# A change to a kernel

A Trainium2 kernel in raw Bass. Each change is traced through the code before it is run; then its result is given, and at the end why.

## The inputs

From the reference program:

~~~python
kernel_name = 'mk_conv_attn_hybrid_d2_conv_nhwc768_r2_c5be90'
~~~

The reference program's inputs, by name, type and shape:

~~~text
x: float32 [4, 32, 32, 384]
L0_conv_in_proj_w: float32 [384, 384]
L0_conv_conv_w: float32 [192, 1, 3, 3]
L0_conv_conv_b: float32 [192]
L0_conv_x_proj_w: float32 [4, 56, 192]
L0_conv_dt_projs_w: float32 [4, 192, 24]
L0_conv_dt_projs_b: float32 [4, 192]
L0_conv_A_logs: float32 [768, 16]
L0_conv_Ds: float32 [768]
L0_conv_out_norm_g: float32 [192]
L0_conv_out_norm_b: float32 [192]
L0_conv_out_proj_w: float32 [384, 192]
L1_attn_w_qkv: float32 [384, 1152]
L1_attn_b_qkv: float32 [1152]
L1_attn_w_proj: float32 [384, 384]
L1_attn_b_proj: float32 [384]
L1_ffn_router_w: float32 [384, 8]
L1_ffn_w1: float32 [8, 384, 1536]
L1_ffn_b1: float32 [8, 1536]
L1_ffn_w2: float32 [8, 1536, 384]
L1_ffn_b2: float32 [8, 384]
~~~

## The kernel

This version passes the check below. Parts that the changes do not touch are left out, as marked.

~~~python
from contextlib import ExitStack
import concourse.bass as bass
from concourse import mybir
ALU = mybir.AluOpType
ACT = mybir.ActivationFunctionType
AX = mybir.AxisListType
F32 = mybir.dt.float32
BF16 = mybir.dt.bfloat16
U32 = mybir.dt.uint32
B, HW, C, DI, N, R, K = 4, 32, 384, 192, 16, 24, 4
S = HW * HW
T = B * S
P = 128
CT = C // P
H2 = P // 2
J = DI // H2
NP = B // 2
NQ = NP * 2 * J
OJ = 2 * J
PART = 3
DR = 2 * R
SR = 2 * N
BR = PART * SR
UN = 2 * N
HALF = S // 2
DELTA_AT = (8, 9, 11, 12)
POOL_AT = 12
DT_AT = 4
ACT_AT = (5, 6, 7, 10)
RING = 4
LAG = 3
PADW = HW + 2
TAPS, PE_TAPS = 9, 5
NT = T // P
TB = S // P
NH = 12
HD = C // NH
E, M = 8, 1536
MT = M // P
CAP = T // E
CPT = CAP // P
GRP = 32
A_LOG_MAX = 84.0
DROPPED = 100000.0
class Count:
    def __init__(self, eng, sem):
        self.eng, self.sem, self.base, self.n, self.loop, self.per = eng, sem, 0, 0, None, 0
    def enter(self, i, per):
        self.base, self.n, self.loop, self.per = self.base + self.n, 0, i, per
    def leave(self, trips):
        assert self.n == self.per, (self.n, self.per)
        self.base, self.n, self.loop = self.base + self.per * trips, 0, None
    def step(self, ins):
        ins.then_inc(self.sem, 1)
        self.n += 1
        v = self.base + self.n
        return v if self.loop is None else self.loop * self.per + v
    def link(self, ins):
        self.eng.wait_ge(self.sem, self.step(ins))
class Region:
    def __init__(self, arena, start, end):
        self.arena, self.at, self.end = arena, start, end
    def take(self, *dims, dtype=F32, rows=P):
        n = 1
        for d in dims:
            n *= d
        cols = n // 2 if dtype == BF16 else n
        assert self.at + cols <= self.end, (self.at, cols, self.end)
        v = self.arena[0:rows, self.at:self.at + cols]
        self.at += cols
        if dtype != F32:
            v = v.bitcast(dtype)
        if len(dims) > 1:
            names = [f"d{i}" for i in range(len(dims))]
            v = v.rearrange(f"p ({' '.join(names)}) -> p {' '.join(names)}", **dict(zip(names[1:], dims[1:])))
        return v
def hybrid_block_kernel(nc, a, out):
    with ExitStack() as ctx:
        def sem(name):
            return ctx.enter_context(nc.semaphore(name))
        z_dram = nc.dram_tensor("z_scratch", (NP, P, J, S), F32, kind="Internal").ap()
        slot_in = nc.dram_tensor("slot_in", (E * CAP, C), F32, kind="Internal").ap()
        slot_out = nc.dram_tensor("slot_out", (E * CAP, C), F32, kind="Internal").ap()
        COLS = 53200
        arena = ctx.enter_context(nc.sbuf_tensor("arena", [P, COLS], F32))
        ALWAYS = 3700
        XY = ALWAYS + NQ * S
        BCD = XY + 16 * S
        always = Region(arena, 0, ALWAYS)
        ident, ones = always.take(P), always.take(P)
        eps_col = always.take(1)
        a_neg = always.take(OJ, 2, N)
# ... lines 93 to 98 left out
        dt_w = always.take(OJ, 2, P)
        xy = Region(arena, ALWAYS, XY).take(NQ, S)
        rb = Region(arena, XY, BCD)
        bc = rb.take(2 * NP, 2, 2, S, dtype=BF16)
        dts = rb.take(2 * NP, 2, S)
        ra = Region(arena, XY, BCD)
        xt = ra.take(2, CT, S)
# ... lines 106 to 109 left out
        rw = Region(arena, BCD, COLS - CPT * C)
        z_sb, xpad, conv_diag = rw.take(J, S), rw.take(J, PADW, PADW), rw.take(J, PE_TAPS, P)
        tap_sum = rw.take(2, S)
        xproj_w = rw.take(K, J, P)
        parts = rw.take(2, PART, S, dtype=BF16)
        rest = rw.take(2, S)
        zeros = Region(arena, COLS - CPT * C, COLS).take(CPT * C)
        rs = Region(arena, BCD, COLS - CPT * C)
        t_abs, t_w = rs.take(S), rs.take(S)
        dlt, dux, decay = rs.take(2, S), rs.take(2, S), rs.take(RING, S)
        hst, c_sb = rs.take(RING, S), rs.take(RING, S)
        wdt_cur = rs.take(2, P)
        tok = Region(arena, XY, BCD).take(NT, C)
        R4 = XY + NT * C
# ... lines 124 to 155 left out
        ps = ctx.enter_context(nc.psum_tensor("ps", [P, 8, 512], F32))
        def pair_of_banks(b):
            return ps[:, b:b + 2, :].rearrange("p b c -> p (b c)")
        SLOT3 = [pair_of_banks(b) for b in (0, 2, 4)]
        B_PS = [pair_of_banks(0), pair_of_banks(2)]
        C_PS, Y_PS = pair_of_banks(4), pair_of_banks(6)
        TAIL_T2 = (0, 1)
        ld_c, ld_x, z_st = sem("ld_consts"), [sem("ld_x0"), sem("ld_x1")], [sem("z_stored0"), sem("z_stored1")]
        pool_set, dve_c, act_c = sem("pool_set"), sem("dve_chain"), sem("act_chain")
# ... lines 165 to 167 left out
        xp_ok, hi_ok, mid_ok, split_ok, dts_ok = (sem(n) for n in ("xproj_filled", "split_hi", "split_mid", "split_steps", "dt_rows_copied"))
        conv_ok = sem("taps_added")
        bc_st = [sem("bc_placed0"), sem("bc_placed1")]
        wdt_ok, dt_ok, dtev_ok, lost_ok, ln_ok = (sem(n) for n in ("dt_weights", "dt_filled", "dt_evacuated", "lost_part", "ln_ready"))
        d_ok, du_ok, pd_ok = sem("delta_ready"), sem("delta_x_ready"), sem("delta_uncorrected")
        u_ok, w_ok = sem("u_ready"), sem("w_ready")
        b_ok, c_ok, c_free, dec_ok = (sem(n) for n in ("b_spread", "c_spread", "c_copied", "decay_ready"))
        p1_ok, sc_ok, p2_ok, ya_ok, yev_ok = (sem(n) for n in ("input_ready", "scanned", "readout_ready", "y_added", "y_evacuated"))
        ld4, ld_t, ld_z, yt_ok, mean_ok, yc_ok, sq_ok, var_ok, yn_ok, af_ok, yg_ok, op_ok, ta_ok = (sem(n) for n in (
            "ld_w4", "ld_tokens", "ld_z", "yt_ready", "mean_filled", "centred", "squared", "var_filled", "normed",
# ... lines 178 to 189 left out
        xt_ok, xtc_ok, h_ok, hg_ok, o_ok, ob_ok, og_ok, yo_st = (sem(n) for n in (
            "slots_turned", "slots_turned_copied", "h_filled", "h_gelu", "o_filled", "o_biased", "o_gelu", "slots_stored"))
        gath, fin_ok, out_st = [sem(f"gathered{g}") for g in range(NT // 4)], sem("final_ready"), sem("out_stored")
        CONSTS = [
# ... lines 194 to 196 left out
            (conv_w, "conv_w"), (gn_sel, "gn_sel"), (gn_back[0:GRP], "gn_back"), (xproj_w, "xproj_w"),
        ]
        LD_C = 16 * len(CONSTS)
        PLACED = 16 * 2 * PART
        block = ctx.enter_context(nc.Block())
        def settled(eng):
            eng.sem_inc(passed, 1)
        @block.sync
        def _(sp):
            for s in (*z_st, *bc_st, yo_st):
                sp.sem_inc(s, 1)
            for r in range(2):
                sp.dma_start(xt[:, r], a["xT"][r]).then_inc(ld_x[r], 16)
            for dst, name in CONSTS:
                sp.dma_start(dst, a[name]).then_inc(ld_c, 16)
            sp.wait_ge(pool_set, 3)
            for e in range(E):
                sp.dma_start(slot_in[e * CAP:(e + 1) * CAP].rearrange("(p i) c -> p (i c)", i=CPT), zeros).then_inc(zero_st, 16)
            def store_z(p):
                for r in range(2):
                    sp.wait_ge(ev_free, 3 + p * 9 + (3 * r + 3))
                    lo = H2 * (1 - r)
                    sp.dma_start(z_dram[p, H2 * r:H2 * r + H2], z_sb[lo:lo + H2]).then_inc(z_st[r], 16)
# ... lines 220 to 225 left out
            with nc.sync.Fori(0, NP) as p:
                for k in range(K):
                    o, dr = k % 2, k // 2
                    sp.wait_ge(split_ok, p * (2 * K) + (4 + 2 * k + 2))
                    for part in range(PART):
                        for m in range(2):
                            sp.dma_start(bc[part * SR:part * SR + SR, p * 2 + o, dr, m, :],
                                         parts[H2 + m * SR:H2 + m * SR + SR, k % 2, part]).then_inc(bc_st[k % 2], 16)
            sp.wait_ge(yev_ok, NQ)
            sp.wait_ge(du_ok, 2 * NQ)
            for r in range(2):
                sp.wait_ge(z_st[r], 1 + 16 * NP)
            sp.dma_start(w_out, a["w_out"]).then_inc(ld4, 16)
            sp.dma_start(mean_w, a["mean_w"]).then_inc(ld4, 16)
# ... lines 240 to 261 left out
            def slots_in(e):
                sp.wait_ge(xt_ok, e * CT)
                sp.dma_start(xe, slot_in_v[e]).then_inc(ld_xe, 16)
            def slots_out(e):
                sp.wait_ge(og_ok, 1 + e * CPT + CPT)
                sp.dma_start(slot_out_v[e], yo).then_inc(yo_st, 16)
# ... lines 268 to 282 left out
        def _(pool):
            pool.memset(xpad, 0.0).then_inc(pool_set, 1)
            pool.memset(eps_col, 1e-5).then_inc(pool_set, 1)
            pool.memset(zeros, 0.0).then_inc(pool_set, 1)
            pool.sem_inc(p2_ok, RING)
            pool.sem_inc(x2s_ok, 2)
            with nc.gpsimd.Fori(0, NP) as p:
                for j in range(J):
                    pool.wait_ge(ev_free, 3 + p * 9 + (6 + j + 1))
                    nc.gpsimd.tensor_copy(xy[:, p * OJ + (J + j), :].rearrange("p (w h) -> p w h", h=HW),
                                          xy[:, p * OJ + j, :].rearrange("p (h w) -> p w h", w=HW)).then_inc(xT_ok, 1)
            def delta_x(q, dr):
                pool.wait_ge(d_ok, q * 2 + (dr + 1))
                nc.gpsimd.tensor_tensor(dux[:, dr], dlt[:, dr], xy[:, q, :], ALU.mult).then_inc(du_ok, 1)
            def read_outs(q, last):
                for u in range(UN):
                    dr, n = divmod(u, N)
                    U = q * UN + u
                    pool.wait_ge(sc_ok, U + 3)
                    pool.wait_ge(c_free, U + 2)
                    nc.gpsimd.tensor_tensor(hst[:, u % RING], hst[:, u % RING], c_sb[:, u % RING], ALU.mult).then_inc(p2_ok, 1)
                    if n == POOL_AT and not (last and dr):
                        delta_x(q + dr, 1 - dr)
            pool.wait_ge(xT_ok, NP * J)
            delta_x(0, 0)
            with nc.gpsimd.Fori(0, NQ - 1) as q:
                read_outs(q, False)
            read_outs(NQ - 1, True)
            with nc.gpsimd.Fori(0, B) as b:
                for i in range(TB):
                    pool.wait_ge(x2_ok, b * TB + (i + 1))
                    nc.gpsimd.tensor_copy(x2[:, b * TB + i, :], x2_cur[:, i]).then_inc(x2s_ok, 1)
            pool.wait_ge(idx_ok, 1)
            pool.wait_ge(zero_st, 16 * E)
            pool.wait_ge(x2s_ok, 2 + NT)
            for i in range(NT):
                pool.indirect_dma_start(out=slot_in, out_offset=bass.IndirectOffsetOnAxis(ap=slot_s[:, i:i + 1], axis=0),
                                        in_=x2[:, i, :], in_offset=None, bounds_check=E * CAP - 1,
                                        oob_is_err=False).then_inc(scat, 16)
            pool.wait_ge(yo_st, 1 + 16 * E)
            pool.wait_ge(o_ok, E * CPT + 2)
            pool.wait_ge(ob_ok, 1 + E * CPT)
            for i in range(NT):
                pool.indirect_dma_start(out=got[:, i, :], out_offset=None, in_=slot_out,
                                        in_offset=bass.IndirectOffsetOnAxis(ap=slot_g[:, i:i + 1], axis=0),
                                        bounds_check=E * CAP - 1, oob_is_err=False).then_inc(gath[i // 4], 16)
        @block.scalar
        def _(act):
            chain = Count(act, act_c)
            act.sem_inc(ev_free, 3)
            act.sem_inc(dts_ok, 2)
            act.sem_inc(c_free, 1)
            act.sem_inc(tpc_ok, 2)
            for s in (t2c_ok, lgc_ok, og_ok):
                act.sem_inc(s, 1)
# ... lines 338 to 358 left out
            def delta_weights(q, dr):
                nc.scalar.activation(wdt_cur[0:DR, dr], dt_w[0:DR, q % OJ, dr, :], ACT.Copy).then_inc(wdt_ok, 1)
            delta_weights(0, 0)
            with nc.scalar.Fori(0, NP) as p:
                for k in range(K):
                    o, dr = k % 2, k // 2
                    act.wait_ge(xp_ok, p * K + (k + 1))
                    act.wait_ge(bc_st[k % 2], p * (K * PLACED // 2) + (1 + k // 2 * PLACED))
                    nc.scalar.activation(parts[H2:P, k % 2, 0], SLOT3[k % 2][H2:P], ACT.Copy).then_inc(hi_ok, 1)
                    nc.scalar.activation(dts[0:DR, p * 2 + o, dr, :], SLOT3[k % 2][0:DR], ACT.Copy).then_inc(dts_ok, 1)
                    act.wait_ge(split_ok, p * (2 * K) + (4 + 2 * k + 1))
                    nc.scalar.activation(parts[H2:P, k % 2, 1], rest[H2:P, k % 2], ACT.Copy).then_inc(mid_ok, 1)
            u_made = [None]
            def delta_parts(q, dr, step):
                jq = q * 2 + dr
                bias = dt_bias[:, q % OJ, dr, :]
                if step == 0:
                    act.wait_ge(dt_ok, jq + 1)
                    if not (isinstance(jq, int) and jq == 0):
                        act.wait_ge(d_ok, jq)
                    settled(act)
                    nc.scalar.activation(dlt[:, dr], C_PS, ACT.Identity, bias=bias).then_inc(dtev_ok, 1)
                elif step == 1:
                    act.wait_ge(dtev_ok, jq + 1)
                    u_made[0] = chain.step(nc.scalar.activation(t_abs, dlt[:, dr], ACT.Abs))
                elif step == 2:
                    act.wait_ge(act_c, u_made[0])
                    nc.scalar.activation(dux[:, dr], t_abs, ACT.Exp, scale=-1.0).then_inc(u_ok, 1)
                else:
                    act.wait_ge(lost_ok, jq + 1)
                    nc.scalar.activation(t_w, t_w, ACT.Ln).then_inc(ln_ok, 1)
            def units(q, first, last):
                for u in range(UN):
                    dr, n = divmod(u, N)
                    U = q * UN + u
                    if n == 0:
                        act.wait_ge(d_ok, q * 2 + (dr + 1))
                    if not (first and u < RING):
                        act.wait_ge(sc_ok, U + (3 - RING))
                        settled(act)
                    nc.scalar.activation(decay[:, u % RING], dlt[:, dr], ACT.Exp,
                                         scale=a_neg[:, q % OJ, dr, n:n + 1]).then_inc(dec_ok, 1)
                    if n == ACT_AT[0] and not (last and dr):
                        delta_parts(q + dr, 1 - dr, 0)
                    act.wait_ge(c_ok, U + 1)
                    act.wait_ge(p2_ok, U + 1)
                    nc.scalar.activation(c_sb[:, u % RING], C_PS, ACT.Copy).then_inc(c_free, 1)
                    if not (last and dr):
                        nq, nd = q + dr, 1 - dr
                        if n == 1:
                            delta_weights(nq, nd)
                        if n in ACT_AT[1:]:
                            delta_parts(nq, nd, ACT_AT.index(n))
            for r in range(2):
                act.wait_ge(z_st[r], 1 + 16 * NP)
            for step in range(len(ACT_AT)):
                delta_parts(0, 0, step)
            act.wait_ge(split_ok, 4 + 2 * K * NP)
            for b in bc_st:
                act.wait_ge(b, 1 + K * NP // 2 * PLACED)
            act.wait_ge(setup, 2)
            units(0, True, False)
            PER = 2
# ... lines 422 to 439 left out
            def turned(b, i):
                act.wait_ge(tp_ok, b * TB + (2 + i + 1))
                act.wait_ge(at_ok, 1 + b * TB)
                nc.scalar.activation(xnT[:, :, i * P:(i + 1) * P],
                                     ps[:, i % 2, 0:C].rearrange("p (t c) -> p t c", t=CT), ACT.Copy).then_inc(tpc_ok, 1)
            def x2_turned(b, i, bank):
                act.wait_ge(t2_ok, b * TB + (i + 2))
                act.wait_ge(lg_ok, b * TB + (i + 1))
                nc.scalar.activation(x2T[:, i % 2], ps[:, bank, 0:C].rearrange("p (t c) -> p t c", t=CT),
                                     ACT.Copy).then_inc(t2c_ok, 1)
            def logits_out(b):
                act.wait_ge(lg_ok, b * TB + (2 + TB))
                settled(act)
                nc.scalar.activation(logit[:, bass.ts(b, TB), :], ps[:, 7, C:C + TB * E].rearrange("p (i e) -> p i e", e=E),
                                     ACT.Copy).then_inc(lgc_ok, 1)
# ... lines 455 to 499 left out
                    nc.scalar.activation(yo[:, i], y_pre[:, i % 2], ACT.Gelu_apprx_tanh).then_inc(og_ok, 1)
        @block.tensor
        def _(pe):
            pe.sem_inc(ya_ok, RING)
            for s in (tp_ok, gr_ok, lg_ok, o_ok):
                pe.sem_inc(s, 2)
            pe.sem_inc(t2_ok, 1)
# ... lines 507 to 550 left out
                                           xy[:, p * OJ + (o * J + j), h * 512:(h + 1) * 512],
                                           start=(j == 0), stop=(j == J - 1))
                    mm.then_inc(xp_ok, 1)
            def spread(q, u, m, dst):
                dr, n = divmod(u, N)
                for h in range(2):
                    mm = pe.matmul(dst[:, h * 512:(h + 1) * 512], sel_lhs[0:BR, n],
                                   bc[0:BR, q // J, dr, m, h * 512:(h + 1) * 512], start=True, stop=True)
                return mm
            def delta_product(q, dr):
                pe.wait_ge(wdt_ok, q * 2 + (dr + 1))
                for h in range(2):
                    mm = pe.matmul(C_PS[:, h * 512:(h + 1) * 512], wdt_cur[0:DR, dr],
                                   dts[0:DR, q // J, dr, h * 512:(h + 1) * 512], start=True, stop=True)
                mm.then_inc(dt_ok, 1)
            def add_y(q, u):
                if u == 0 and not (isinstance(q, int) and q == 0):
                    pe.wait_ge(yev_ok, q)
                pe.wait_ge(p2_ok, q * UN + (u + 1 + RING))
                for h in range(2):
                    mm = pe.matmul(Y_PS[:, h * 512:(h + 1) * 512], ident, hst[:, u % RING, h * 512:(h + 1) * 512],
                                   start=(u == 0), stop=(u == UN - 1))
                mm.then_inc(ya_ok, 1)
            def add_trailing_y(q, u, first):
                if u >= LAG:
                    add_y(q, u - LAG)
                elif not first:
                    add_y(q - 1, UN - LAG + u)
            def tile_steps(q, first, last):
                for u in range(UN):
                    dr, n = divmod(u, N)
                    U = q * UN + u
                    pe.wait_ge(sc_ok, U + 1)
                    spread(q, u, 0, B_PS[u % 2]).then_inc(b_ok, 1)
                    after_dt = n == DT_AT + 1 and not (last and dr)
                    if after_dt:
                        add_trailing_y(q, u, first)
                        pe.wait_ge(dtev_ok, q * 2 + (dr + 2))
                    pe.wait_ge(c_free, U + 1)
                    spread(q, u, 1, C_PS).then_inc(c_ok, 1)
                    if not after_dt:
                        add_trailing_y(q, u, first)
                    if n == DT_AT and not (last and dr):
                        pe.wait_ge(c_free, U + 2)
                        delta_product(q + dr, 1 - dr)
            pe.wait_ge(dts_ok, 2 + 1)
            delta_product(0, 0)
            pe.wait_ge(split_ok, 4 + 2 * K * NP)
            pe.wait_ge(dts_ok, 2 + K * NP)
            for b in bc_st:
                pe.wait_ge(b, 1 + K * NP // 2 * PLACED)
# ... lines 602 to 609 left out
            def mean_sums(c):
                pe.wait_ge(yt_ok, c * J + J)
                for j in range(J):
                    mm = pe.matmul(ps[:, 0, :], mean_w, yt[:, j], start=(j == 0), stop=(j == J - 1))
                mm.then_inc(mean_ok, 1)
            def square_sums(c):
                pe.wait_ge(sq_ok, c * J + J)
                for j in range(J):
                    mm = pe.matmul(ps[:, 1, :], mean_w, ysq[:, j], start=(j == 0), stop=(j == J - 1))
                mm.then_inc(var_ok, 1)
            def out_proj(c, r, tiles):
                lo = H2 * r
                pe.wait_ge(yg_ok, 1 + c * J + J)
                for i in tiles:
                    pe.wait_ge(ta_ok, c * 8 + (4 * r + i + 1))
                    for j in range(J):
                        mm = pe.matmul(ps[:, 2 + i, 0:C], yg[lo:lo + H2, j, i * P:(i + 1) * P], w_out[lo:lo + H2, j],
                                       start=(j == 0), stop=(j == J - 1))
                    mm.then_inc(op_ok, 1)
            def gated_steps(c, last):
                out_proj(c, 0, range(2))
                if not last:
                    mean_sums(c + 1)
                out_proj(c, 0, range(2, 4))
                out_proj(c, 1, range(1))
                if not last:
                    square_sums(c + 1)
                out_proj(c, 1, range(1, 4))
# ... lines 638 to 644 left out
            def turn(b, i):
                pe.wait_ge(xn5_ok, b * TB + (i + 1))
                pe.wait_ge(tpc_ok, b * TB + (i + 1))
                for t in range(CT):
                    mm = pe.transpose(ps[:, i % 2, t * P:(t + 1) * P], xn5[:, i % 2, t * P:(t + 1) * P], ident)
                mm.then_inc(tp_ok, 1)
            def add_gram(b, i):
                if i == 0:
                    pe.wait_ge(ta2_ok, 1 + b * TB)
                for t in range(CT):
                    mm = pe.matmul(ps[:, 2 + t, 0:C + 1], xn5[:, i % 2, t * P:(t + 1) * P], xn5[:, i % 2],
                                   start=(i == 0), stop=(i == TB - 1))
                mm.then_inc(gr_ok, 1)
            def turn_x2(b, i, bank):
                if i == 0:
                    pe.wait_ge(lgc_ok, 1 + b)
                pe.wait_ge(x2_ok, b * TB + (i + 1))
                for t in range(CT):
                    mm = pe.transpose(ps[:, bank, t * P:(t + 1) * P], x2_cur[:, i, t * P:(t + 1) * P], ident)
                mm.then_inc(t2_ok, 1)
            def logits(b, i):
                pe.wait_ge(t2c_ok, 1 + b * TB + (i + 1))
                for t in range(CT):
                    mm = pe.matmul(ps[:, 7, C + i * E:C + (i + 1) * E], x2T[:, i % 2, t], rt_w[:, t],
                                   start=(t == 0), stop=(t == CT - 1))
                mm.then_inc(lg_ok, 1)
            def router_step(b, s):
                if s >= 1:
                    logits(b, s - 1)
                if s < TB:
                    turn_x2(b, s, 7)
# ... lines 676 to 761 left out
        def _(dve):
# ... lines 763 to 821 left out
            with nc.vector.Fori(0, NP) as p:
                for k in range(K):
                    dve.wait_ge(split_ok, p * (2 * K) + (2 * k + 2))
                    dve.wait_ge(hi_ok, p * K + (k + 1))
                    nc.vector.tensor_tensor(rest[H2:P, k % 2], SLOT3[k % 2][H2:P], parts[H2:P, k % 2, 0],
                                            ALU.subtract).then_inc(split_ok, 1)
                    dve.wait_ge(mid_ok, p * K + (k + 1))
                    nc.vector.tensor_tensor(parts[H2:P, k % 2, 2], rest[H2:P, k % 2], parts[H2:P, k % 2, 1],
                                            ALU.subtract).then_inc(split_ok, 1)
            def delta(q, dr, step):
                jq = q * 2 + dr
                if step == 0:
                    dve.wait_ge(u_ok, jq + 1)
                    nc.vector.tensor_scalar(t_w, dux[:, dr], 1.0, None, ALU.add).then_inc(w_ok, 1)
                elif step == 1:
                    dve.wait_ge(w_ok, jq + 1)
                    nc.vector.scalar_tensor_tensor(out=t_abs, in0=t_w, scalar=-1.0, in1=dux[:, dr],
                                                   op0=ALU.add, op1=ALU.subtract).then_inc(lost_ok, 1)
                elif step == 2:
                    dve.wait_ge(ln_ok, jq + 1)
                    nc.vector.scalar_tensor_tensor(out=dlt[:, dr], in0=dlt[:, dr], scalar=0.0, in1=t_w,
                                                   op0=ALU.max, op1=ALU.add).then_inc(pd_ok, 1)
                elif step == 3:
                    dve.wait_ge(pd_ok, jq + 1)
                    nc.vector.tensor_tensor(dlt[:, dr], dlt[:, dr], t_abs, ALU.subtract).then_inc(d_ok, 1)
            def evacuate_y(q):
                dve.wait_ge(ya_ok, q * UN + (UN + RING))
                dve.wait_ge(du_ok, q * 2 + 2)
                nc.vector.scalar_tensor_tensor(out=xy[:, q, :], in0=xy[:, q, :], scalar=d_sum[:, q % OJ, :], in1=Y_PS,
                                               op0=ALU.mult, op1=ALU.add).then_inc(yev_ok, 1)
            def scans(q, first, last):
                for u in range(UN):
                    dr, n = divmod(u, N)
                    U = q * UN + u
                    if n == 0:
                        dve.wait_ge(du_ok, q * 2 + (dr + 1))
                    if u == LAG and not first:
                        evacuate_y(q - 1)
                    dve.wait_ge(b_ok, U + 1)
                    nc.vector.tensor_tensor(B_PS[u % 2], B_PS[u % 2], dux[:, dr], ALU.mult).then_inc(p1_ok, 1)
                    dve.wait_ge(p1_ok, U + 1)
                    dve.wait_ge(dec_ok, U + 1)
                    dve.wait_ge(ya_ok, U + 1)
                    h, f, x = hst[:, u % RING], decay[:, u % RING], B_PS[u % 2]
                    if dr:
                        h, f, x = h[:, ::-1], f[:, ::-1], x[:, ::-1]
                    nc.vector.tensor_tensor_scan(h, f, x, 0.0, ALU.mult, ALU.add).then_inc(sc_ok, 1)
                    if n in DELTA_AT and not (last and dr):
                        delta(q + dr, 1 - dr, DELTA_AT.index(n))
# ... lines 871 to 878 left out
            def add_orders(c):
                p, h = c // 2, c % 2
                dve.wait_ge(yg_ok, 1 + c * J)
                for j in range(J):
                    nc.vector.tensor_tensor(yt[:, j].rearrange("p (h w) -> p h w", w=HW),
                                            xy[:, p * OJ + j, :].rearrange("p (h w) -> p h w", w=HW)[:, bass.ts(h, HW // 2), :],
                                            xy[:, p * OJ + (J + j), :].rearrange("p (w h) -> p h w", h=HW)[:, bass.ts(h, HW // 2), :],
                                            ALU.add).then_inc(yt_ok, 1)
            def centre(c):
                dve.wait_ge(mean_ok, c + 1)
                for j in range(J):
                    nc.vector.tensor_tensor(yt[:, j], yt[:, j], ps[:, 0, :], ALU.subtract).then_inc(yc_ok, 1)
            def scale_down(c):
                dve.wait_ge(std_ok, c + 1)
                chain.link(nc.vector.reciprocal(rst4, rst4))
                for j in range(J):
                    nc.vector.tensor_tensor(yt[:, j], yt[:, j], rst4, ALU.mult).then_inc(yn_ok, 1)
            def gate_y(c):
                dve.wait_ge(ld_z, c * 16 + 16)
                dve.wait_ge(op_ok, 1 + c * 8)
                for j in range(J):
                    dve.wait_ge(af_ok, c * J + (j + 1))
                    nc.vector.tensor_tensor(yg[:, j], yt[:, j], z4[:, j], ALU.mult).then_inc(yg_ok, 1)
# ... lines 902 to 918 left out
            def gated_steps(c, last):
                if not last:
                    add_orders(c + 1)
                add_tokens(c, 0, range(2))
                if not last:
                    centre(c + 1)
                add_tokens(c, 0, range(2, 4))
                add_tokens(c, 1, range(1))
                if not last:
                    scale_down(c + 1)
                    gate_y(c + 1)
                add_tokens(c, 1, range(1, 4))
# ... lines 931 to 944 left out
            def attend(b, g):
                for i in range(4 * g, 4 * g + 4):
                    dve.wait_ge(at_ok, 1 + b * TB + (i + 1))
                    row = tok[:, b * TB + i, :]
                    nc.vector.tensor_tensor(row, row, ps[:, 3 + i % 2, 0:C], ALU.add).then_inc(ta2_ok, 1)
            def stats(b, g):
                dve.wait_ge(ta2_ok, 1 + b * TB + (4 * g + 4))
                settled(dve)
                for i in range(4 * g, 4 * g + 4):
                    ins = nc.vector.bn_stats(bst5[:, i], tok[:, b * TB + i, :])
                chain.link(ins)
                settled(dve)
                for i in range(4 * g, 4 * g + 4):
                    ins = nc.vector.bn_aggr(mv5[:, i], bst5[:, i])
                ins.then_inc(tvar_ok, 1)
            def normalise(b, g):
                dve.wait_ge(tstd_ok, b * 2 + (g + 2))
                chain.link(nc.vector.reciprocal(rstd5[:, 4 * g:4 * g + 4], rstd5[:, 4 * g:4 * g + 4]))
                dve.wait_ge(t2_ok, 1 + b * TB)
                dve.wait_ge(x2s_ok, 2 + b * TB)
                for i in range(4 * g, 4 * g + 4):
                    nc.vector.tensor_scalar(x2_cur[:, i], tok[:, b * TB + i, :], mv5[:, i, 0:1], rstd5[:, i],
                                            ALU.subtract, ALU.mult).then_inc(x2_ok, 1)
            chain.link(nc.vector.memset(xn5[:, :, C:C + 1], 1.0))
            def token_norm(b, i):
                dve.wait_ge(gr_ok, b * TB + (i + 1))
                nc.vector.tensor_scalar(xn5[:, i % 2, 0:C], tok[:, b * TB + i, :], tstat[:, b * TB + i, 0:1],
                                        trstd[:, b * TB + i, :], ALU.subtract, ALU.mult).then_inc(xn5_ok, 1)
# ... lines 973 to 1044 left out
def _layouts(i):
# ... lines 1046 to 1061 left out
    for im in range(2):
# ... lines 1063 to 1069 left out
    for im in range(2):
# ... lines 1071 to 1077 left out
    rows = lambda v: v.reshape((CT, P) + v.shape[1:]).swapaxes(0, 1)
# ... lines 1079 to 1097 left out
    d["head_mask"] = np.tile((pp[:, None] // HD == pp[None] // HD).astype(f) / np.sqrt(f(HD)), (1, CT))
# ... lines 1099 to 1101 left out
def kernel(**inputs):
# ... lines 1103 to 1108 left out
    for name, v in _layouts({k: np.asarray(v) for k, v in inputs.items()}).items():
# ... lines 1110 to 1112 left out
        aps[name] = nc.dram_tensor(f"in_{name}", v.shape, dt, kind="ExternalInput").ap()
    out = nc.dram_tensor("out_0", (T, C), F32, kind="ExternalOutput").ap()
# ... lines 1115 to 1118 left out
~~~

## The check

Each version is built for the chip and then run in the instruction-level simulator with its race detector on. The run must end, and the outputs must be finite and agree with the reference within bounds. A version can fail by a data race, a semaphore race, a deadlock, NaN or inf, wrong values, a read of memory that it has not written, or a refusal by the build. The simulator fills memory that was never written with NaN and refuses most reads of bytes that still belong to an earlier tile.

## Change 1, to the kernel above

~~~diff
--- before.py
+++ after.py
@@ -27,8 +27,13 @@
 POOL_AT = 12
 DT_AT = 4
 ACT_AT = (5, 6, 7, 10)
-RING = 4
-LAG = 3
+ON_POOL = (2, 5, 8, 11, 14)
+NSLOT = 3
+HRING = 8
+CRING = 4
+LEAD = 4
+LAG = 4
+AHEAD = 2
 PADW = HW + 2
 TAPS, PE_TAPS = 9, 5
 NT = T // P
@@ -57,6 +62,29 @@
         return v if self.loop is None else self.loop * self.per + v
     def link(self, ins):
         self.eng.wait_ge(self.sem, self.step(ins))
+def pool_units(u):
+    return u // N * len(ON_POOL) + sum(n in ON_POOL for n in range(u % N))
+def ring_uses(units, slot, ring, before):
+    return sum(u % ring == slot for u in units if u < before)
+POOL_UNITS = [u for u in range(UN) if u % N in ON_POOL]
+FED = {slot: ring_uses(POOL_UNITS, slot, HRING, UN) for slot in range(HRING)}
+VEC = N - len(ON_POOL)
+DELTA = "delta"
+def event(n):
+    return n + (n > DT_AT)
+def slot_holder(e):
+    e -= NSLOT
+    if e < 0:
+        e = max(k for k in range(N + 1) if k % NSLOT == (e + NSLOT) % NSLOT) - (N + 1)
+        return e
+    if e == DT_AT + 1:
+        return DELTA
+    return e - (e > DT_AT)
+def decay_slot(n):
+    return sum(k not in ON_POOL for k in range(n)) % NSLOT
+def decay_holder(n):
+    vec = [k for k in range(-N, N) if k % N not in ON_POOL]
+    return max(k for k in vec if k < n and decay_slot(k % N) == decay_slot(n))
 class Region:
     def __init__(self, arena, start, end):
         self.arena, self.at, self.end = arena, start, end
@@ -78,6 +106,7 @@
     with ExitStack() as ctx:
         def sem(name):
             return ctx.enter_context(nc.semaphore(name))
+        bc_dram = nc.dram_tensor("bc_rows", (2 * NP, 2, 2, SR, S), F32, kind="Internal").ap()
         z_dram = nc.dram_tensor("z_scratch", (NP, P, J, S), F32, kind="Internal").ap()
         slot_in = nc.dram_tensor("slot_in", (E * CAP, C), F32, kind="Internal").ap()
         slot_out = nc.dram_tensor("slot_out", (E * CAP, C), F32, kind="Internal").ap()
@@ -85,7 +114,7 @@
         arena = ctx.enter_context(nc.sbuf_tensor("arena", [P, COLS], F32))
         ALWAYS = 3700
         XY = ALWAYS + NQ * S
-        BCD = XY + 16 * S
+        BCD = XY + 12 * S
         always = Region(arena, 0, ALWAYS)
         ident, ones = always.take(P), always.take(P)
         eps_col = always.take(1)
@@ -99,7 +128,7 @@
         dt_w = always.take(OJ, 2, P)
         xy = Region(arena, ALWAYS, XY).take(NQ, S)
         rb = Region(arena, XY, BCD)
-        bc = rb.take(2 * NP, 2, 2, S, dtype=BF16)
+        bc = rb.take(2 * NP, 2, S, dtype=BF16)
         dts = rb.take(2 * NP, 2, S)
         ra = Region(arena, XY, BCD)
         xt = ra.take(2, CT, S)
@@ -113,11 +142,12 @@
         xproj_w = rw.take(K, J, P)
         parts = rw.take(2, PART, S, dtype=BF16)
         rest = rw.take(2, S)
+        rows = rw.take(2, S)
         zeros = Region(arena, COLS - CPT * C, COLS).take(CPT * C)
         rs = Region(arena, BCD, COLS - CPT * C)
         t_abs, t_w = rs.take(S), rs.take(S)
-        dlt, dux, decay = rs.take(2, S), rs.take(2, S), rs.take(RING, S)
-        hst, c_sb = rs.take(RING, S), rs.take(RING, S)
+        dlt, dux, decay = rs.take(2, S), rs.take(2, S), rs.take(NSLOT, S)
+        hst, c_sb = rs.take(HRING, S), rs.take(CRING, S)
         wdt_cur = rs.take(2, P)
         tok = Region(arena, XY, BCD).take(NT, C)
         R4 = XY + NT * C
@@ -157,8 +187,10 @@
         def pair_of_banks(b):
             return ps[:, b:b + 2, :].rearrange("p b c -> p (b c)")
         SLOT3 = [pair_of_banks(b) for b in (0, 2, 4)]
-        B_PS = [pair_of_banks(0), pair_of_banks(2)]
-        C_PS, Y_PS = pair_of_banks(4), pair_of_banks(6)
+        Y_PS = pair_of_banks(6)
+        def slot_of(n):
+            return SLOT3[event(n) % NSLOT]
+        DT_PS = SLOT3[(DT_AT + 1) % NSLOT]
         TAIL_T2 = (0, 1)
         ld_c, ld_x, z_st = sem("ld_consts"), [sem("ld_x0"), sem("ld_x1")], [sem("z_stored0"), sem("z_stored1")]
         pool_set, dve_c, act_c = sem("pool_set"), sem("dve_chain"), sem("act_chain")
@@ -171,7 +203,9 @@
         wdt_ok, dt_ok, dtev_ok, lost_ok, ln_ok = (sem(n) for n in ("dt_weights", "dt_filled", "dt_evacuated", "lost_part", "ln_ready"))
         d_ok, du_ok, pd_ok = sem("delta_ready"), sem("delta_x_ready"), sem("delta_uncorrected")
         u_ok, w_ok = sem("u_ready"), sem("w_ready")
-        b_ok, c_ok, c_free, dec_ok = (sem(n) for n in ("b_spread", "c_spread", "c_copied", "decay_ready"))
+        b_ok, dec_ok, in_ok = (sem(n) for n in ("b_spread", "decay_ready", "input_on_pool"))
+        rows_ok, rows_st = sem("rows_copied"), [sem("rows_stored0"), sem("rows_stored1")]
+        c_ld, b_ld = [sem(f"c_row{i}") for i in range(CRING)], [sem(f"b_row{i}") for i in range(HRING)]
         p1_ok, sc_ok, p2_ok, ya_ok, yev_ok = (sem(n) for n in ("input_ready", "scanned", "readout_ready", "y_added", "y_evacuated"))
         ld4, ld_t, ld_z, yt_ok, mean_ok, yc_ok, sq_ok, var_ok, yn_ok, af_ok, yg_ok, op_ok, ta_ok = (sem(n) for n in (
             "ld_w4", "ld_tokens", "ld_z", "yt_ready", "mean_filled", "centred", "squared", "var_filled", "normed",
@@ -197,13 +231,13 @@
             (conv_w, "conv_w"), (gn_sel, "gn_sel"), (gn_back[0:GRP], "gn_back"), (xproj_w, "xproj_w"),
         ]
         LD_C = 16 * len(CONSTS)
-        PLACED = 16 * 2 * PART
+        PLACED = 16 * PART
         block = ctx.enter_context(nc.Block())
         def settled(eng):
             eng.sem_inc(passed, 1)
         @block.sync
         def _(sp):
-            for s in (*z_st, *bc_st, yo_st):
+            for s in (*z_st, *bc_st, *rows_st, yo_st):
                 sp.sem_inc(s, 1)
             for r in range(2):
                 sp.dma_start(xt[:, r], a["xT"][r]).then_inc(ld_x[r], 16)
@@ -228,9 +262,44 @@
                     o, dr = k % 2, k // 2
                     sp.wait_ge(split_ok, p * (2 * K) + (4 + 2 * k + 2))
                     for part in range(PART):
-                        for m in range(2):
-                            sp.dma_start(bc[part * SR:part * SR + SR, p * 2 + o, dr, m, :],
-                                         parts[H2 + m * SR:H2 + m * SR + SR, k % 2, part]).then_inc(bc_st[k % 2], 16)
+                        sp.dma_start(bc[part * SR:part * SR + SR, p * 2 + o, dr, :],
+                                     parts[H2:H2 + SR, k % 2, part]).then_inc(bc_st[k % 2], 16)
+                    sp.wait_ge(rows_ok, p * K + (k + 1))
+                    sp.dma_start(bc_dram[p * 2 + o, dr].rearrange("m r s -> (m r) s"), rows[H2:P, k % 2]).then_inc(rows_st[k % 2], 16)
+            def row_to(dst, q, dr, m, n, done):
+                for im in range(2):
+                    sp.dma_start(dst[H2 * im:H2 * im + H2], bc_dram[q // J, dr, m, im * N + n, :].partition_broadcast(H2)).then_inc(done, 16)
+            def b_row(q, u, first):
+                dr, n = divmod(u, N)
+                if not (first and u < HRING):
+                    sp.wait_ge(ya_ok, q * UN + (u + 1))
+                row_to(hst[:, u % HRING], q, dr, 0, n, b_ld[u % HRING])
+            def c_row(q, u, first):
+                dr, n = divmod(u, N)
+                if not (first and u < CRING):
+                    sp.wait_ge(p2_ok, q * UN + (u + 1))
+                row_to(c_sb[:, u % CRING], q, dr, 1, n, c_ld[u % CRING])
+            def feed(q, first, last):
+                for u in range(UN):
+                    if u + AHEAD < UN:
+                        if u + AHEAD in POOL_UNITS:
+                            b_row(q, u + AHEAD, first)
+                    elif not last and u + AHEAD - UN in POOL_UNITS:
+                        b_row(q + 1, u + AHEAD - UN, False)
+                    c_row(q, u, first)
+            sp.wait_ge(split_ok, 4 + 2 * K * NP)
+            sp.wait_ge(dts_ok, 2 + K * NP)
+            for k in range(2):
+                sp.wait_ge(z_st[k], 1 + 16 * NP)
+                sp.wait_ge(bc_st[k], 1 + K * NP // 2 * PLACED)
+                sp.wait_ge(rows_st[k], 1 + K * NP // 2 * 16)
+            for u in range(AHEAD):
+                if u in POOL_UNITS:
+                    b_row(0, u, True)
+            feed(0, True, False)
+            with nc.sync.Fori(1, NQ - 1) as q:
+                feed(q, False, False)
+            feed(NQ - 1, False, True)
             sp.wait_ge(yev_ok, NQ)
             sp.wait_ge(du_ok, 2 * NQ)
             for r in range(2):
@@ -284,7 +353,7 @@
             pool.memset(xpad, 0.0).then_inc(pool_set, 1)
             pool.memset(eps_col, 1e-5).then_inc(pool_set, 1)
             pool.memset(zeros, 0.0).then_inc(pool_set, 1)
-            pool.sem_inc(p2_ok, RING)
+            pool.sem_inc(p2_ok, CRING)
             pool.sem_inc(x2s_ok, 2)
             with nc.gpsimd.Fori(0, NP) as p:
                 for j in range(J):
@@ -294,17 +363,30 @@
             def delta_x(q, dr):
                 pool.wait_ge(d_ok, q * 2 + (dr + 1))
                 nc.gpsimd.tensor_tensor(dux[:, dr], dlt[:, dr], xy[:, q, :], ALU.mult).then_inc(du_ok, 1)
+            def make_input(q, u):
+                dr, slot = u // N, u % HRING
+                pool.wait_ge(du_ok, q * 2 + (dr + 1))
+                pool.wait_ge(b_ld[slot], q * (32 * FED[slot]) + 32 * (ring_uses(POOL_UNITS, slot, HRING, u) + 1))
+                nc.gpsimd.tensor_tensor(hst[:, slot], hst[:, slot], dux[:, dr], ALU.mult).then_inc(in_ok, 1)
             def read_outs(q, last):
                 for u in range(UN):
                     dr, n = divmod(u, N)
                     U = q * UN + u
+                    if u + LEAD < UN:
+                        if u + LEAD in POOL_UNITS:
+                            make_input(q, u + LEAD)
+                    elif not last and u + LEAD - UN in POOL_UNITS:
+                        make_input(q + 1, u + LEAD - UN)
                     pool.wait_ge(sc_ok, U + 3)
-                    pool.wait_ge(c_free, U + 2)
-                    nc.gpsimd.tensor_tensor(hst[:, u % RING], hst[:, u % RING], c_sb[:, u % RING], ALU.mult).then_inc(p2_ok, 1)
+                    pool.wait_ge(c_ld[u % CRING], q * (32 * UN // CRING) + 32 * (u // CRING + 1))
+                    nc.gpsimd.tensor_tensor(hst[:, u % HRING], hst[:, u % HRING], c_sb[:, u % CRING], ALU.mult).then_inc(p2_ok, 1)
                     if n == POOL_AT and not (last and dr):
                         delta_x(q + dr, 1 - dr)
             pool.wait_ge(xT_ok, NP * J)
             delta_x(0, 0)
+            for u in range(LEAD):
+                if u in POOL_UNITS:
+                    make_input(0, u)
             with nc.gpsimd.Fori(0, NQ - 1) as q:
                 read_outs(q, False)
             read_outs(NQ - 1, True)
@@ -331,7 +413,6 @@
             chain = Count(act, act_c)
             act.sem_inc(ev_free, 3)
             act.sem_inc(dts_ok, 2)
-            act.sem_inc(c_free, 1)
             act.sem_inc(tpc_ok, 2)
             for s in (t2c_ok, lgc_ok, og_ok):
                 act.sem_inc(s, 1)
@@ -364,10 +445,12 @@
                     o, dr = k % 2, k // 2
                     act.wait_ge(xp_ok, p * K + (k + 1))
                     act.wait_ge(bc_st[k % 2], p * (K * PLACED // 2) + (1 + k // 2 * PLACED))
-                    nc.scalar.activation(parts[H2:P, k % 2, 0], SLOT3[k % 2][H2:P], ACT.Copy).then_inc(hi_ok, 1)
+                    act.wait_ge(rows_st[k % 2], p * (K * 16 // 2) + (1 + k // 2 * 16))
+                    nc.scalar.activation(parts[H2:H2 + SR, k % 2, 0], SLOT3[k % 2][H2:H2 + SR], ACT.Copy).then_inc(hi_ok, 1)
+                    nc.scalar.activation(rows[H2:P, k % 2], SLOT3[k % 2][H2:P], ACT.Copy).then_inc(rows_ok, 1)
                     nc.scalar.activation(dts[0:DR, p * 2 + o, dr, :], SLOT3[k % 2][0:DR], ACT.Copy).then_inc(dts_ok, 1)
                     act.wait_ge(split_ok, p * (2 * K) + (4 + 2 * k + 1))
-                    nc.scalar.activation(parts[H2:P, k % 2, 1], rest[H2:P, k % 2], ACT.Copy).then_inc(mid_ok, 1)
+                    nc.scalar.activation(parts[H2:H2 + SR, k % 2, 1], rest[H2:H2 + SR, k % 2], ACT.Copy).then_inc(mid_ok, 1)
             u_made = [None]
             def delta_parts(q, dr, step):
                 jq = q * 2 + dr
@@ -377,7 +460,7 @@
                     if not (isinstance(jq, int) and jq == 0):
                         act.wait_ge(d_ok, jq)
                     settled(act)
-                    nc.scalar.activation(dlt[:, dr], C_PS, ACT.Identity, bias=bias).then_inc(dtev_ok, 1)
+                    nc.scalar.activation(dlt[:, dr], DT_PS, ACT.Identity, bias=bias).then_inc(dtev_ok, 1)
                 elif step == 1:
                     act.wait_ge(dtev_ok, jq + 1)
                     u_made[0] = chain.step(nc.scalar.activation(t_abs, dlt[:, dr], ACT.Abs))
@@ -393,16 +476,20 @@
                     U = q * UN + u
                     if n == 0:
                         act.wait_ge(d_ok, q * 2 + (dr + 1))
-                    if not (first and u < RING):
-                        act.wait_ge(sc_ok, U + (3 - RING))
-                        settled(act)
-                    nc.scalar.activation(decay[:, u % RING], dlt[:, dr], ACT.Exp,
-                                         scale=a_neg[:, q % OJ, dr, n:n + 1]).then_inc(dec_ok, 1)
+                    if n in ON_POOL:
+                        held, dst = slot_holder(event(n)), slot_of(n)
+                    else:
+                        held, dst = decay_holder(n), decay[:, decay_slot(n)]
+                    if held == DELTA and last and dr:
+                        held = slot_holder(DT_AT + 1)
+                    if held == DELTA:
+                        act.wait_ge(dtev_ok, q * 2 + (dr + 2))
+                    elif not (first and dr * N + held < 0):
+                        act.wait_ge(sc_ok, q * UN + (dr * N + held + 3))
+                    settled(act)
+                    nc.scalar.activation(dst, dlt[:, dr], ACT.Exp, scale=a_neg[:, q % OJ, dr, n:n + 1]).then_inc(dec_ok, 1)
                     if n == ACT_AT[0] and not (last and dr):
                         delta_parts(q + dr, 1 - dr, 0)
-                    act.wait_ge(c_ok, U + 1)
-                    act.wait_ge(p2_ok, U + 1)
-                    nc.scalar.activation(c_sb[:, u % RING], C_PS, ACT.Copy).then_inc(c_free, 1)
                     if not (last and dr):
                         nq, nd = q + dr, 1 - dr
                         if n == 1:
@@ -414,8 +501,9 @@
             for step in range(len(ACT_AT)):
                 delta_parts(0, 0, step)
             act.wait_ge(split_ok, 4 + 2 * K * NP)
-            for b in bc_st:
-                act.wait_ge(b, 1 + K * NP // 2 * PLACED)
+            for k in range(2):
+                act.wait_ge(bc_st[k], 1 + K * NP // 2 * PLACED)
+                act.wait_ge(rows_st[k], 1 + K * NP // 2 * 16)
             act.wait_ge(setup, 2)
             units(0, True, False)
             PER = 2
@@ -500,7 +588,7 @@
                     nc.scalar.activation(yo[:, i], y_pre[:, i % 2], ACT.Gelu_apprx_tanh).then_inc(og_ok, 1)
         @block.tensor
         def _(pe):
-            pe.sem_inc(ya_ok, RING)
+            pe.sem_inc(ya_ok, HRING)
             for s in (tp_ok, gr_ok, lg_ok, o_ok):
                 pe.sem_inc(s, 2)
             pe.sem_inc(t2_ok, 1)
@@ -551,24 +639,25 @@
                                            xy[:, p * OJ + (o * J + j), h * 512:(h + 1) * 512],
                                            start=(j == 0), stop=(j == J - 1))
                     mm.then_inc(xp_ok, 1)
-            def spread(q, u, m, dst):
+            def spread(q, u):
                 dr, n = divmod(u, N)
+                dst = slot_of(n)
                 for h in range(2):
                     mm = pe.matmul(dst[:, h * 512:(h + 1) * 512], sel_lhs[0:BR, n],
-                                   bc[0:BR, q // J, dr, m, h * 512:(h + 1) * 512], start=True, stop=True)
-                return mm
+                                   bc[0:BR, q // J, dr, h * 512:(h + 1) * 512], start=True, stop=True)
+                mm.then_inc(b_ok, 1)
             def delta_product(q, dr):
                 pe.wait_ge(wdt_ok, q * 2 + (dr + 1))
                 for h in range(2):
-                    mm = pe.matmul(C_PS[:, h * 512:(h + 1) * 512], wdt_cur[0:DR, dr],
+                    mm = pe.matmul(DT_PS[:, h * 512:(h + 1) * 512], wdt_cur[0:DR, dr],
                                    dts[0:DR, q // J, dr, h * 512:(h + 1) * 512], start=True, stop=True)
                 mm.then_inc(dt_ok, 1)
             def add_y(q, u):
                 if u == 0 and not (isinstance(q, int) and q == 0):
                     pe.wait_ge(yev_ok, q)
-                pe.wait_ge(p2_ok, q * UN + (u + 1 + RING))
+                pe.wait_ge(p2_ok, q * UN + (u + 1 + CRING))
                 for h in range(2):
-                    mm = pe.matmul(Y_PS[:, h * 512:(h + 1) * 512], ident, hst[:, u % RING, h * 512:(h + 1) * 512],
+                    mm = pe.matmul(Y_PS[:, h * 512:(h + 1) * 512], ident, hst[:, u % HRING, h * 512:(h + 1) * 512],
                                    start=(u == 0), stop=(u == UN - 1))
                 mm.then_inc(ya_ok, 1)
             def add_trailing_y(q, u, first):
@@ -576,22 +665,23 @@
                     add_y(q, u - LAG)
                 elif not first:
                     add_y(q - 1, UN - LAG + u)
+            def slot_free(q, dr, e, first, last):
+                held = slot_holder(e)
+                if held == DELTA and last and dr:
+                    held = slot_holder(DT_AT + 1)
+                if held == DELTA:
+                    pe.wait_ge(dtev_ok, q * 2 + (dr + 2))
+                elif not (first and dr * N + held < 0):
+                    pe.wait_ge(sc_ok, q * UN + (dr * N + held + 3))
             def tile_steps(q, first, last):
                 for u in range(UN):
                     dr, n = divmod(u, N)
-                    U = q * UN + u
-                    pe.wait_ge(sc_ok, U + 1)
-                    spread(q, u, 0, B_PS[u % 2]).then_inc(b_ok, 1)
-                    after_dt = n == DT_AT + 1 and not (last and dr)
-                    if after_dt:
-                        add_trailing_y(q, u, first)
-                        pe.wait_ge(dtev_ok, q * 2 + (dr + 2))
-                    pe.wait_ge(c_free, U + 1)
-                    spread(q, u, 1, C_PS).then_inc(c_ok, 1)
-                    if not after_dt:
-                        add_trailing_y(q, u, first)
+                    if n not in ON_POOL:
+                        slot_free(q, dr, event(n), first, last)
+                        spread(q, u)
+                    add_trailing_y(q, u, first)
                     if n == DT_AT and not (last and dr):
-                        pe.wait_ge(c_free, U + 2)
+                        slot_free(q, dr, DT_AT + 1, first, last)
                         delta_product(q + dr, 1 - dr)
             pe.wait_ge(dts_ok, 2 + 1)
             delta_product(0, 0)
@@ -823,10 +913,10 @@
                 for k in range(K):
                     dve.wait_ge(split_ok, p * (2 * K) + (2 * k + 2))
                     dve.wait_ge(hi_ok, p * K + (k + 1))
-                    nc.vector.tensor_tensor(rest[H2:P, k % 2], SLOT3[k % 2][H2:P], parts[H2:P, k % 2, 0],
+                    nc.vector.tensor_tensor(rest[H2:H2 + SR, k % 2], SLOT3[k % 2][H2:H2 + SR], parts[H2:H2 + SR, k % 2, 0],
                                             ALU.subtract).then_inc(split_ok, 1)
                     dve.wait_ge(mid_ok, p * K + (k + 1))
-                    nc.vector.tensor_tensor(parts[H2:P, k % 2, 2], rest[H2:P, k % 2], parts[H2:P, k % 2, 1],
+                    nc.vector.tensor_tensor(parts[H2:H2 + SR, k % 2, 2], rest[H2:H2 + SR, k % 2], parts[H2:H2 + SR, k % 2, 1],
                                             ALU.subtract).then_inc(split_ok, 1)
             def delta(q, dr, step):
                 jq = q * 2 + dr
@@ -845,7 +935,7 @@
                     dve.wait_ge(pd_ok, jq + 1)
                     nc.vector.tensor_tensor(dlt[:, dr], dlt[:, dr], t_abs, ALU.subtract).then_inc(d_ok, 1)
             def evacuate_y(q):
-                dve.wait_ge(ya_ok, q * UN + (UN + RING))
+                dve.wait_ge(ya_ok, q * UN + (UN + HRING))
                 dve.wait_ge(du_ok, q * 2 + 2)
                 nc.vector.scalar_tensor_tensor(out=xy[:, q, :], in0=xy[:, q, :], scalar=d_sum[:, q % OJ, :], in1=Y_PS,
                                                op0=ALU.mult, op1=ALU.add).then_inc(yev_ok, 1)
@@ -857,12 +947,19 @@
                         dve.wait_ge(du_ok, q * 2 + (dr + 1))
                     if u == LAG and not first:
                         evacuate_y(q - 1)
-                    dve.wait_ge(b_ok, U + 1)
-                    nc.vector.tensor_tensor(B_PS[u % 2], B_PS[u % 2], dux[:, dr], ALU.mult).then_inc(p1_ok, 1)
-                    dve.wait_ge(p1_ok, U + 1)
-                    dve.wait_ge(dec_ok, U + 1)
-                    dve.wait_ge(ya_ok, U + 1)
-                    h, f, x = hst[:, u % RING], decay[:, u % RING], B_PS[u % 2]
+                    h = hst[:, u % HRING]
+                    if n in ON_POOL:
+                        f, x = slot_of(n), h
+                        dve.wait_ge(in_ok, q * len(POOL_UNITS) + (pool_units(u) + 1))
+                        dve.wait_ge(dec_ok, U + 1)
+                    else:
+                        f, x = decay[:, decay_slot(n)], slot_of(n)
+                        seen = q * (2 * VEC) + (u - pool_units(u) + 1)
+                        dve.wait_ge(b_ok, seen)
+                        nc.vector.tensor_tensor(x, x, dux[:, dr], ALU.mult).then_inc(p1_ok, 1)
+                        dve.wait_ge(p1_ok, seen)
+                        dve.wait_ge(dec_ok, U + 1)
+                        dve.wait_ge(ya_ok, U + 1)
                     if dr:
                         h, f, x = h[:, ::-1], f[:, ::-1], x[:, ::-1]
                     nc.vector.tensor_tensor_scan(h, f, x, 0.0, ALU.mult, ALU.add).then_inc(sc_ok, 1)
~~~

### Trace

1. The diff in order.
 - Constants: RING becomes HRING 8, CRING 4, NSLOT 3, with LAG 4, LEAD 4, AHEAD 2. Helpers give unit counts and slot holders.
 - Memory: `bc_dram` is new, BCD falls to XY+12*S, bc loses its m dimension, `rows` is added, and decay/hst change size.
 - PSUM: B_PS/C_PS become three rotating slots, with DT_PS fixed.
 - Semaphores: c_ok/c_free go. in_ok, rows_ok, rows_st, c_ld and b_ld arrive, and PLACED is 48.
 - SP stores rows and feeds B and C rows by DMA. Pool makes five inputs per direction.
 - ACT copies `rows`, writes decay into PSUM for pool units, and drops the C copy.
 - PE spreads only vector units. DVE narrows the split and has two scan forms.

2. Space. NQ=12, so XY=3700+12288=15988 and BCD=28276.
 - bc takes 4*2*1024/2=4096 columns and dts 8192, filling 12288 exactly. tok is 32*384=12288, also exact.
 - The rw/rs limit is 53200-1536=51664, leaving 23388 columns.
 - rw is 3072+3468+1920+2048+1536+3072+2048+2048=19212. rs is 2048+2048+2048+3072+8192+4096+256=21760, leaving 1628 columns, or 6512 bytes.
 - The remaining users of `ra` are left out. xt takes 6144 of 12288, and the total cannot be formed.

3. Do the new overlays race? Relative to BCD, hst is 9216-17408 and c_sb 17408-21504. They lie over tap_sum (end), xproj_w, parts, rest and rows (17164-19212).
 - The first B DMA writes slot 2 at 11264, over xproj_w and parts. SP first waits `split_ok, 4 + 2 * K * NP`, `dts_ok`, z_st, bc_st and rows_st. PE's reads lead through xp_ok to dts_ok, so they are over.
 - DVE's scan of unit 7 writes slot 7 (16384-17408), which touches rows. The scan of unit 2 waited in_ok, Pool waited b_ld, and SP had waited rows_st. That closes it.
 - Early wdt_cur at 21504 lies beyond rw's end.
 - R4=28276 is unchanged but now meets t_abs. SP's printed tail loads wait yev_ok 12 and du_ok 24, after the last readers.

4. PSUM slots. Events of units 0..15 are 0,1,2,3,4,6..16, and delta is event 5.
 - Slot 0 holds units 0,3,5,8,11,14. Slot 1 holds 1,4,6,9,12,15. Slot 2 holds 2,delta,7,10,13.
 - `slot_holder(0)`: the maximum k divisible by 3 is 15, and 15-17=-2 is unit 14 of the previous direction. Event 1 gives -1, event 2 gives -3, event 6 gives 3, and event 8 gives DELTA.
 - Unit 7 waits dtev_ok 2q+dr+2, and delta jq=2q+dr+1 evacuates to jq+1. In the last direction, `held = slot_holder(DT_AT + 1)` gives unit 2, correctly.
 - sc_ok starts at 2, consistent with Pool's `U + 3`, so held+3 means that the holder's scan is complete.

5. Decay slots. Vector units 0,1,3,4,6,7,9,10,12,13,15 take slots 0,1,2,0,1,2,0,1,2,0,1. Across the seam, 0 waits for 13, 1 for 15 and 3 for 12. Unit 3 with q=1 waits 32-4+3=31, which is unit 28 of q=0 done. This holds.

6. Ring counts. POOL_UNITS are 2,5,8,11,14,18,21,24,27,30, with slots 2,5,0,3,6 twice each, so FED=2 and 64 increments come per q.
 - Unit 18 in q=1 waits 64+64=128, its fourth use. The two DMAs give 32, and the wait is for the full count.
 - b_row waits ya_ok U+1. From 8, that means U-8 was added. c_row waits p2_ok U+1 from 4, so U-4 was read.
 - c_ld for q=11,u=31 is 11*256+256=3072. DVE's seen at the end is 11*22+22=264. in_ok ends at 120.

7. Does AHEAD 2 against LEAD 4 deadlock? Pool at step U asks for B of U+4, which SP issues at feed U+2 after c_row U+1.
 - c_row needs p2_ok U+2, and Pool already gave U+4. b_row needs ya_ok U+5, so U-4 must be added, at PE step U.
 - That add needs p2_ok U+1, already present. PE's slot_free(U) needs scans up to about U-2, whose inputs exist.
 - Seam: at step 30 Pool wants unit 2 of q+1, which needs (q,26) added, at PE step 30. That step has no spread. No cycle appears.

8. Delta across engines. Pool's unit 18 input comes at step 14, after delta_x at step 12. Unit 2 of q+1 comes at step 30, after step 28.
 - ACT overwrites dux[:,1-dr] at n=7 after waiting for scan 3. Scans are in order, and in_ok covers Pool's reads.
 - Evacuation at DVE u=4 needs PE step 3, whose slot_free needs scan 0. PE's add_y(q,0) is at step 4. This runs.

9. Operands. A pool-fed scan takes decay from PSUM and x from SBUF. A vector one takes the reverse, so each has one PSUM input. Its in-place output has the same pattern and reversal as x. Pool touches SBUF only, and ACT's PSUM writes are fp32.

10. Data. rows[64:128] maps to `(m r)`, 2*32. row_to reads `im * N + n`. Row order comes from _layouts, partly left out, so it cannot be checked fully. q//J equals p*2+o.

11. The added ACT copy sits after the hi_ok activation: `rows[H2:P, k % 2], SLOT3[k % 2][H2:P]`. Of ACT's semaphores DVE waits only hi_ok there, and it reads `SLOT3[k % 2][H2:H2 + SR]`. Can both read banks 0-1, partitions 64-95, together? Yes. Neither waits for rows_ok.
 - The earlier neighbour, dts, read only partitions 0-47. The Trainium skill's PSUM page counts ACT reads beside DVE reads in one bank and quadrant as a collision.
 - No write is involved, so a conventional memory race does not follow. Whether the check reports a read pair is not settled by the printed lines.

12. Reuse of that slot. The first spread waits `dts_ok, 2 + K * NP`. The dts copy follows the rows copy on ACT's strict FIFO. rows_st waits for parity 0 are 1,17 then 33,49, matching completed stores. The loop's own xproj waits are left out.

13. Weighing. Slot holders, ring counts, delta timing and overlays all close. The riskiest new access is SP's write into hst over an earlier unit, closed by b_row's `sp.wait_ge(ya_ok, q * UN + (u + 1))`. One exposure remains: the read-read overlap of step 11, which would be a bank conflict if reported. The forecast is a pass, with that as the leading alternative.

Verdict before the run: it passes the check (chance of passing: 64 in 100).

### Result

The version failed with a data race.

~~~text
PsumBankConflict: PSUM bank conflict (core 0): DVE READ(ps) and the earlier Activation READ(ps) both use PSUM bank 0, partitions 64-95, and nothing orders them: the earlier instruction is Activation instruction #38 and engine DVE is only synchronized with Activation instructions through #37.
Prior Instruction I-2096 : ACT Activation out=[dt.float32@arena_set+3450240:[[53200, 64], [1, 1024]]] in=[dt.float32@ps_set+262144:[[4096, 64], [1, 1024]], 0, 1, 0] func=ActivationFunctionType.Copy  update:S[rows_copied]++1
Current Instruction I-5446 : DVE TensorTensor wait:S[split_hi]>=R[DVE_tmp_5443] out=[dt.float32@arena_set+3448192:[[53200, 32], [1, 1024]]] in=[dt.float32@ps_set+262144:[[4096, 32], [1, 1024]], dt.bfloat16@arena_set+6890240:[[106400, 32], [1, 1024]]] op=AluOpType.subtract  update:S[split_steps]++1
~~~

## Trying a fix

Step 11 found it. Prior I-2096, Activation #38, is the `rows` copy updating `rows_copied`; current I-5446 is DVE's subtract, synchronized through #37, the `hi_ok` copy. Both read bank 0, partitions 64-95. DVE must also wait for `rows_ok`.

~~~diff
--- before.py
+++ after.py
@@ -914,4 +914,5 @@
                     dve.wait_ge(split_ok, p * (2 * K) + (2 * k + 2))
                     dve.wait_ge(hi_ok, p * K + (k + 1))
+                    dve.wait_ge(rows_ok, p * K + (k + 1))
                     nc.vector.tensor_tensor(rest[H2:H2 + SR, k % 2], SLOT3[k % 2][H2:H2 + SR], parts[H2:H2 + SR, k % 2, 0],
                                             ALU.subtract).then_inc(split_ok, 1)
~~~

`rows_ok` starts at zero and gains one per k, so `p * K + (k + 1)` names exactly this copy and orders DVE's read after it. The copy needs only earlier row stores, never this subtract, so no cycle arises. The dts read stays on partitions 0-47. No space or count changes. The main risk is a second fault in the scan phase, which the first run may not have reached; the slot and ring counts there close on paper. Chance of passing: 82 in 100.

The patched version passed the check.

The run confirms that the patched version passes; it was not run on a chip. The patch cures the fault and gives up only the overlap of DVE's subtract with the `rows` copy. The older `hi_ok` wait is now implied by the `rows_ok` wait. The forecast's "needs only earlier row stores" is false: on ACT's queue the copy also stands behind the waits on `xp_ok` and `bc_st`. The printed waits still form no cycle. PE's waits in front of the matmuls that raise `xp_ok` are left out, so for those the evidence is that the patched run ended.

## Why change 1 failed

The rule comes from the message and from the Trainium skill's PSUM page: two engines on one bank and quadrant collide, reads against reads included. Before the change, the ACT instruction after the first copy read only `[0:DR]`, partitions 0-47, outside the quadrants of DVE's read. A chip can be harmed too: where the two reads overlap in time, the page measures ScalarE-read with VectorE-read as status 1004, with mostly wrong data in the readers.

The trace in hindsight. Step 11 found the exact pair, then set it aside: "No write is involved, so a conventional memory race does not follow." That sentence is true of the bytes, but the rule that the same step cites goes by bank and quadrant and includes read pairs. Step 11 also noted which partitions the older neighbour reads, so the comparison that decides the case was already on the page.

Step 13 went wrong: it called SP's write into `hst` the riskiest new access, ranked the overlap as only "a bank conflict if reported", and forecast a pass. The `hst` write is ordered by its wait, while nothing ordered the pair of step 11. The slot holders of step 4 and the ring counts of step 6 hold, and the patched version, which leaves them unchanged, passed.

To carry over. When an instruction is added after one whose semaphore releases another engine, and nothing else orders the two engines, compare the PSUM bank and 32-partition quadrants of the added instruction with what the released engine touches. Two unordered accesses by different engines to one bank and quadrant count as a conflict, even if both are reads.
